# A change to a kernel

A Trainium2 kernel in raw Bass. Each change is traced through the code before it is run; then its result is given, and at the end why.

## The inputs

From the reference program:

~~~python
kernel_name = 'mk_lm_tower_d1_tok_ids1024_r4_90a37d'
~~~

The reference program's inputs, by name, type and shape:

~~~text
x: int32 [4, 2048]
L0_tok_weight: float32 [8000, 256]
L0_attn_Wd_q_w: float32 [256, 128]
L0_attn_Wd_q_b: float32 [128]
L0_attn_Wu_q_w: float32 [128, 256]
L0_attn_Wu_q_b: float32 [256]
L0_attn_Wq_r_w: float32 [128, 256]
L0_attn_Wq_r_b: float32 [256]
L0_attn_Wk_r_w: float32 [256, 256]
L0_attn_Wk_r_b: float32 [256]
L0_attn_Wd_kv_w: float32 [256, 128]
L0_attn_Wd_kv_b: float32 [128]
L0_attn_Wu_k_w: float32 [128, 256]
L0_attn_Wu_k_b: float32 [256]
L0_attn_Wu_v_w: float32 [128, 256]
L0_attn_Wu_v_b: float32 [256]
L0_attn_Wo_w: float32 [256, 256]
L0_attn_Wo_b: float32 [256]
L0_ffn_w_router: float32 [256, 32]
L0_ffn_w_gate: float32 [32, 256, 256]
L0_ffn_w_up: float32 [32, 256, 256]
L0_ffn_w_down: float32 [32, 256, 256]
~~~

## The kernel

This version passes the check below. Parts that the changes do not touch are left out, as marked.

~~~python
from contextlib import ExitStack
import numpy as np
# ... lines 3 to 8 stand in the diff
ALU = mybir.AluOpType
AX = mybir.AxisListType
P = 128
BATCH, SEQ, DM = 4, 2048, 256
T = BATCH * SEQ
HEADS, HD = 16, 16
LATENT = 128
EXPERTS, FF = 32, 256
CAP = -(-5 * T // (4 * EXPERTS))
# ... lines 18 to 20 left out
SCALE = float(1.0 / np.sqrt(np.float32(HEADS + LATENT + LATENT)))
CH = 512
CT = CH // P
CPB = SEQ // CH
# ... lines 25 to 33 stand in the diff
ROW = 2 * DM + 4
def semaphores(nc, ctx):
# ... lines 36 to 39 left out
    def sem(name):
        taken.append(nc.alloc_semaphore(name))
        return taken[-1]
    ctx.callback(clear)
    return sem
def phase_a(nc, dram, out):
    with ExitStack() as ctx:
        def sb(name, shape, dt=F32):
            return ctx.enter_context(nc.sbuf_tensor(name, shape, dt))
        sem = semaphores(nc, ctx)
        cos_sb = sb("cos_sb", [P, SEQ])
        sin_sb = sb("sin_sb", [P, SEQ])
        ident = sb("ident_a", [P, P])
# ... lines 53 to 69 left out
        normed_t = sb("normed_t", [P, 2, KD, CH])
        lat = sb("lat", [P, 2, 2, CH])
# ... lines 72 to 79 stand in the diff
        ps_r = ctx.enter_context(nc.psum_tensor("ps_r", [P, 4, CH], F32))
        ident_in = sem("ident_in_a")
# ... lines 82 to 84 left out
        rows_in = [sem(f"rows_in{i}") for i in range(4)]
# ... lines 86 to 98 left out
        rot_ps = [sem("rot_ps_q"), sem("rot_ps_k")]
        cont_ps = [sem("cont_ps_q"), sem("cont_ps_k")]
# ... lines 101 to 115 stand in the diff
            return b * (CPB // ring * n) + (k // ring) * n
        with nc.Block() as block:
            @block.sync
            def _(sp):
                for i in range(4):
                    sp.dma_start(ids[:, i, :], dram["ids"][i]).then_inc(ids_in[i], 16)
                sp.dma_start(ident[:], dram["ident"]).then_inc(ident_in, 16)
# ... lines 123 to 131 left out
                def chunk(b, k, last):
                    par = k % 2
# ... lines 134 to 137 left out
                    row = b * SEQ + k * CH
                    sp.wait_ge(rows_in[k], b * (16 * CT) + 16 * CT)
                    sp.dma_start(dram["emb"][bass.ds(row, CH)].rearrange("(t p) n -> p t n", p=P), emb[:, k]).then_inc(emb_out[k], 16)
                    sp.wait_ge(val_ok, after(b, k, 2))
                    for t in range(CT):
                        dst = dram["vext"][bass.ds(b * QUAD, QUAD), k * CH + t * P:k * CH + (t + 1) * P, :]
# ... lines 144 to 153 stand in the diff
                        chunk(b, k, False)
                for k in range(CPB):
                    chunk(BATCH - 1, k, True)
                for par in range(2):
                    sp.wait_ge(val_out[par], NCH // 2 * CT * 16)
                    sp.wait_ge(parts_out[par], NCH // 2 * STORES * 16)
# ... lines 160 to 162 left out
            def _(pool):
# ... lines 164 to 184 left out
                def chunk(b, k, last):
# ... lines 186 to 192 left out
                    pool.tensor_tensor(sums[:, 0, 0, :], terms[:, 0, 0, :], terms[:, 0, 1, :], ALU.subtract).then_inc(sums_ok[0], 1)
                    pool.tensor_tensor(sums[:, 0, 1, :], terms[:, 0, 2, :], terms[:, 0, 3, :], ALU.add).then_inc(sums_ok[0], 1)
# ... lines 195 to 203 stand in the diff
                    for k in range(CPB):
                        chunk(b, k, False)
                for k in range(CPB):
                    chunk(BATCH - 1, k, True)
            @block.tensor
            def _(pe):
                def transpose(b, k):
                    pe.wait_ge(norm_ok, after(b, k, CT))
                    pe.wait_ge(nt_ok, b * CPB + k)
                    for t in range(CT):
                        for d in range(KD):
                            last = pe.transpose(ps_t[:, d, t * P:(t + 1) * P], normed[:, t, d * P:(d + 1) * P], ident[:])
                    last.then_inc(trans_ok, 1)
# ... lines 217 to 223 left out
                def rotary(b, k, x):
# ... lines 225 to 229 left out
                    for eo in range(2):
                        cols = slice(eo * P, (eo + 1) * P)
# ... lines 232 to 254 left out
                def chunk(b, k, last):
                    more = not (last and k == CPB - 1)
                    nxt = (b, k + 1) if k + 1 < CPB else (b + 1, 0)
                    rotary(b, k, 0)
                    content(b, k, 0)
                    values(b, k)
                    if more:
                        transpose(*nxt)
                    rotary(b, k, 1)
                    if more:
                        pe.wait_ge(val_ok, after(b, k, 2))
                        latent(*nxt)
                    content(b, k, 1)
# ... lines 268 to 273 left out
            def _(act):
# ... lines 275 to 283 left out
                act.wait_ge(const_in, 16 * NCONST)
                copy_lat(0, 0)
# ... lines 286 to 294 stand in the diff
                    if more:
                        copy_nt(*nxt)
                    split(b, k, 0)
                    if more:
                        copy_lat(*nxt)
                    split(b, k, 1)
                with act.Fori(0, BATCH - 1) as b:
# ... lines 302 to 306 left out
            def _(dve):
# ... lines 308 to 320 left out
                def rope_terms(b, k, x):
                    pos = slice(k * CH, (k + 1) * CH)
# ... lines 323 to 325 left out
                    for n, (eo, tab) in enumerate(((0, cos_sb), (1, sin_sb), (1, cos_sb), (0, sin_sb))):
                        dve.scalar_tensor_tensor(terms[:, x, n, :], ps_r[:, eo, :], b_cols[:, 2 + 4 * x + eo:3 + 4 * x + eo],
                                                 tab[:, pos], ALU.add, ALU.mult).then_inc(terms_ok[x], 1)
# ... lines 329 to 342 stand in the diff
                normalise(0, 0)
                row_stats(0, 1)
                dve.wait_ge(stats_raw, 2 * CT)
                row_moments(0, 1)
# ... lines 347 to 358 stand in the diff
                        dve.wait_ge(val_ps, after(b, k, 2) - (1 - h))
                        dve.tensor_tensor(val[:, k % 2, 2 * h:2 * h + 2, :, 0:HD],
                                          ps_l[:, h, :].rearrange("p (t h d) -> p t h d", t=2, d=HD),
                                          bv_twice, ALU.add).then_inc(val_ok, 1)
# ... lines 363 to 367 left out
                    if ahead:
                        row_moments(*ahead)
# ... lines 370 to 438 stand in the diff
        rows_in = [sem("max_rows_in0"), sem("max_rows_in1")]
        pv_ok = [sem(f"pv_ok{i}") for i in range(SLOTS_PV)]
        weighted_ok = sem("weighted_ok")
        denom_in = [sem("denom_in0"), sem("denom_in1")]
        recip_ok = sem("recip_ok")
        recip_out = [sem("recip_out0"), sem("recip_out1")]
# ... lines 445 to 470 stand in the diff
                        load_queries(quad, par, qt, stacks_in[par])
                def load_vals(quad, par):
                    for half in range(2):
                        src = dram["vext"][bass.ds(quad, 1), half * (SEQ // 2):(half + 1) * (SEQ // 2)]
                        sp.dma_start(vals[:, par, half * (KT // 2):(half + 1) * (KT // 2)],
                                     src.rearrange("q (k p) n -> (q p) k n", p=P)).then_inc(vals_in[par], 16)
# ... lines 477 to 485 stand in the diff
                        row = VW * j + HD
                        sp.dma_start(denom[32 * j:32 * j + 32, lu % 2, :], weighted[row:row + 1, lu % 2, :].rearrange("a (p c) -> a p c", p=32)).then_inc(denom_in[lu % 2], 16)
                    sp.wait_ge(recip_ok, step * UNITS + lu + 1)
                    scratch = dram["recip"][lu % 2]
                    sp.dma_start(scratch.rearrange("j (p c) -> (j p) c", p=32), recip[:, lu % 2, :]).then_inc(recip_out[lu % 2], 16)
                    sp.wait_ge(recip_out[lu % 2], step * (UNITS // 2 * 16) + (lu // 2) * 16 + 16)
                    rows = scratch.rearrange("j (a t) -> j a t", a=1).to_broadcast([QUAD, VW, CH])
                    sp.dma_start(recip_rows[:, lu % 2, :], rows).then_inc(recip_in[lu % 2], 16)
                    sp.wait_ge(heads_ok, step * UNITS + lu + 1)
                    dst = dram["att"][bass.ds((step * 2 + lu // 4) * QUAD, QUAD), :, (lu % 4) * CH:(lu % 4 + 1) * CH]
                    sp.dma_start(dst.rearrange("a d t -> (a d) t"), heads_out[:, lu % 2, :]).then_inc(heads_out_done[lu % 2], 16)
                sp.dma_start(ident_f[:], dram["ident"]).then_inc(ident_in, 16)
                load_keys(0, 0, early_in)
                load_queries(0, 0, 0, early_in)
# ... lines 500 to 505 stand in the diff
                        q = lu // 4
                        if not (first and lu == 0):
                            finish(*((step, lu - 1) if lu else (step - 1, UNITS - 1)))
                        if lu % 4 == 0 and not (last and q == 1):
                            if not (first and q == 0):
                                sp.wait_ge(weighted_ok, step * UNITS + lu)
# ... lines 512 to 517 left out
                with sp.Fori(1, STEPS - 1) as step:
                    step_of(step, False, False)
                step_of(STEPS - 1, False, True)
                finish(STEPS - 1, UNITS - 1)
                for i in range(2):
# ... lines 523 to 542 stand in the diff
                    pool.tensor_tensor(heads_out[:, lu % 2, :], weighted[:, lu % 2, :], recip_rows[:, lu % 2, :], ALU.mult).then_inc(heads_ok, 1)
                def step_of(step, first, last):
                    for lu in range(UNITS):
                        if not (first and lu == 0):
                            normalise(*((step, lu - 1) if lu else (step - 1, UNITS - 1)))
                        if not (last and lu == UNITS - 1):
# ... lines 549 to 551 left out
                with pool.Fori(1, STEPS - 1) as step:
                    step_of(step, False, False)
                step_of(STEPS - 1, False, True)
                normalise(STEPS - 1, UNITS - 1)
            @block.tensor
# ... lines 557 to 598 stand in the diff
                            pe.wait_ge(vals_in[par], step * 32 + 32)
                    for j in range(QUAD):
                        mm = pe.matmul(ps_o[32 * j:32 * j + 32, :], vals[:, par, k, VW * j:VW * (j + 1)],
                                       probs[:, (n + j) % RING, :], start=k == 0, stop=k == KT - 1)
                    mm.then_inc(pv_ok[n // QUAD % SLOTS_PV], 1)
# ... lines 604 to 659 stand in the diff
                step_of(STEPS - 1, False, True)
                copy_weighted(STEPS - 1, UNITS - 1)
            @block.vector
# ... lines 663 to 679 stand in the diff
                    dve.wait_ge(recip_out[lu % 2], step * (UNITS // 2 * 16) + (lu // 2) * 16)
                    dve.reciprocal(recip[:, lu % 2, :], denom[:, lu % 2, :]).then_inc(recip_ok, 1)
                dve.wait_ge(ident_in, 16)
                dve.tensor_copy(ident[:], ident_f[:]).then_inc(ident_ok, 1)
# ... lines 684 to 695 stand in the diff
                    step_of(step, False, False)
                step_of(STEPS - 1, False, True)
                reciprocals(STEPS - 1, UNITS - 1)
EXPERT_RING = 4
class ExpertWeights:
    def __init__(self, nc, ctx):
        shape = [P, EXPERT_RING, 2 * KD, FF]
# ... lines 703 to 705 left out
        sem = semaphores(nc, ctx)
        self.gate_up_in = [sem(f"gate_up_in{i}") for i in range(EXPERT_RING)]
        self.down_in = [sem(f"down_in{i}") for i in range(EXPERT_RING)]
    def load(self, sp, dram, s, k):
        e = s * (2 * EXPERT_RING) + 2 * k
        for dst, name, done in ((self.gate, "w_gate", self.gate_up_in), (self.up, "w_up", self.gate_up_in), (self.down, "w_down", self.down_in)):
            src = dram[name][bass.ds(e, 2)].rearrange("e (d p) f -> p (e d) f", p=P)
            for h in range(2):
                sp.dma_start(dst[:, k, 2 * h:2 * h + 2], src[:, 2 * h:2 * h + 2]).then_inc(done[k], 16)
def phase_c(nc, dram, out, experts):
    NCONST = 6
    FAR = float(1 << 20)
    with ExitStack() as ctx:
        def sb(name, shape, dt=F32):
            return ctx.enter_context(nc.sbuf_tensor(name, shape, dt))
        sem = semaphores(nc, ctx)
        ident = sb("ident_c", [P, P])
# ... lines 723 to 741 left out
        rows = sb("rows_c", [P, CPB, CT, ROW])
# ... lines 743 to 752 left out
        places = sb("places", [P, 2, CT, EXPERTS])
        own_place = sb("own_place", [P, 2, CT, EXPERTS])
        place = sb("place", [P, 2, CT])
# ... lines 756 to 758 left out
        ps_p = ctx.enter_context(nc.psum_tensor("ps_p", [P, 2, CH], F32))
        ps_t = ctx.enter_context(nc.psum_tensor("ps_tc", [P, KD, CH], F32))
        ps_l = ctx.enter_context(nc.psum_tensor("ps_lc", [P, CT, EXPERTS], F32))
# ... lines 762 to 802 left out
        def after(b, k, n=1):
            return b * (CPB * n) + (k + 1) * n
        def before(b, k, n=1):
# ... lines 806 to 845 left out
                def chunk(b, k, last):
                    if not last:
                        sp.wait_ge(bias_ok, after(b, k))
                        load_emb(b + 1, k)
                    if not (last and k + 3 >= CPB):
                        load_next_heads(b, k + 1)
                    row = b * SEQ + k * CH
                    sp.wait_ge(base_ok, after(b, k))
                    sp.wait_ge(gate_ok, after(b, k))
                    sp.dma_start(dram["rows"][bass.ds(row, CH)].rearrange("(t p) n -> p t n", p=P), rows[:, k]).then_inc(rows_out[k], 16)
                    sp.dma_start(out[bass.ds(row, CH)].rearrange("(t p) n -> p t n", p=P), rows[:, k, :, DM:2 * DM]).then_inc(rows_out[k], 16)
                    if not (last and k + 3 >= CPB):
                        sp.wait_ge(scattered[(k - 1) % CPB], b * (16 * CT) + (16 * CT if k else 0))
                        load_tokens(*nxt(b, k, 3))
                    if last and k < EXPERT_RING:
                        experts.load(sp, dram, 0, k)
# ... lines 862 to 889 left out
                def chunk(b, k, last):
                    pool.wait_ge(token_in[k], b * 16 + 16)
                    pool.wait_ge(slot_ok, after(b, k))
                    if not (last and k + 2 >= CPB):
                        root(*nxt(b, k, 2))
                    if not (last and k + 3 >= CPB):
                        add_bias(*nxt(b, k, 3))
                    for t in range(CT):
                        pool.indirect_dma_start(
                            dram["slot_token"], bass.IndirectOffsetOnAxis(ap=slot[:, k, t:t + 1], axis=0),
                            token_no[:, k, t:t + 1], None, bounds_check=SLOTS - 1, oob_is_err=False).then_inc(scattered[k], 16)
# ... lines 901 to 913 left out
                def transpose(b, k):
                    pe.wait_ge(norm_ok, after(b, k, CT))
                    pe.wait_ge(trans_ok, before(b, k))
                    for t in range(CT):
                        for d in range(KD):
                            mm = pe.transpose(ps_t[:, d, t * P:(t + 1) * P], rows[:, k, t, d * P:(d + 1) * P], ident[:])
                    mm.then_inc(trans_ps, 1)
# ... lines 921 to 942 left out
                def chunk(b, k, last):
                    logits(b, k)
                    if not (last and k + 2 >= CPB):
                        project(*nxt(b, k, 2))
                    count(b, k)
                    if not (last and k == CPB - 1):
                        transpose(*nxt(b, k))
# ... lines 950 to 955 left out
                def chunk(b, k, last):
                    act.wait_ge(below_ok, after(b, k))
                    act.activation(expd[:, k % 2], below_top[:, k % 2], ACT.Exp).then_inc(exp_ok, 1)
                    if not (last and k == CPB - 1):
                        copy_t(*nxt(b, k))
# ... lines 961 to 1064 left out
def phase_d(nc, dram, out, experts):
    PAIRS_E = EXPERTS // 2
    RING = EXPERT_RING
    STEPS = PAIRS_E // RING
# ... lines 1069 to 1072 left out
    with ExitStack() as ctx:
        def sb(name, shape, dt=F32):
            return ctx.enter_context(nc.sbuf_tensor(name, shape, dt))
        sem = semaphores(nc, ctx)
        ident = sb("ident_d", [P, P])
        w_gate, w_up, w_down = experts.gate, experts.up, experts.down
        tokens = sb("tokens_d", [P, RING, NB], I32)
        rows = sb("rows_d", [P, RING, NB, ROW])
# ... lines 1081 to 1094 left out
        rows_in = [sem(f"rows_in_d{i}") for i in range(RING)]
# ... lines 1096 to 1105 left out
        def after(s, k, n=1):
            return s * (RING * n) + (k + 1) * n
        def before(s, k, n=1):
# ... lines 1109 to 1117 left out
        with nc.Block() as block:
# ... lines 1119 to 1170 left out
            def _(pe):
                def transpose(s, k):
                    pe.wait_ge(rows_in[k], s * (NB * 16) + NB * 16)
                    for i in range(NB):
                        b = NT * k + i // 2
                        if i % 2 == 0 and not (isinstance(s, int) and s == 0 and b < 2):
                            pe.wait_ge(trans_ok, s * (RING * NT) + b - 1)
                        for d in range(KD):
                            mm = pe.transpose(ps_t[b % 2][:, d, i % 2 * P:(i % 2 + 1) * P], rows[:, k, i, d * P:(d + 1) * P], ident[:])
                        if i % 2 or i == NB - 1:
                            mm.then_inc(trans_ps, 1)
                def gate_up(s, k, e):
                    for bank, w, done, free in ((ps_g, w_gate, gate_ps, silu_ok), (ps_u, w_up, up_ps, hidden_ok)):
                        for m in range(2):
                            pe.wait_ge(free, s * (4 * RING) + 4 * k + 2 * e)
                            for d in range(KD):
                                by_half = rows_t[:, k % 2, d, :].rearrange("p (b e c) -> p b e c", e=2, c=HALF)
                                mm = pe.matmul(bank[m][:, 0:CAP], w[:, k, KD * e + d, m * P:(m + 1) * P],
                                               by_half[:, :, e, :], start=d == 0, stop=d == KD - 1)
                            mm.then_inc(done, 1)
                def down(s, k, i):
                    n = NB * k + i
                    pe.wait_ge(result_ok[n % 2], s * (RING * NB // 2) + n // 2)
                    for e in range(2):
                        pe.wait_ge(hidden_ok, s * (4 * RING) + 4 * k + 2 * e + 2)
                        for f in range(FF // P):
                            mm = pe.matmul(ps_y[n % 2][e * HALF:(e + 1) * HALF, 0:DM], hidden[:, k % 2, e, f, i * HALF:(i + 1) * HALF],
# ... lines 1198 to 1213 left out
            def _(act):
                def copy_t(s, k):
                    for i in range(NT):
                        b = NT * k + i
                        cols = min(2 * P, PS - 2 * P * i)
# ... lines 1219 to 1233 left out
            def _(dve):
# ... lines 1235 to 1241 left out
                def add(s, k, i):
# ... lines 1243 to 1245 left out
                    dve.scalar_tensor_tensor(result[:, k % 2, i, :], ps_y[n % 2][:, 0:DM], rows[:, k, i, 2 * DM:2 * DM + 1],
                                             rows[:, k, i, DM:2 * DM], ALU.mult, ALU.add).then_inc(result_ok[n % 2], 1)
                def pair(s, k, last):
                    multiply(s, k, 0)
                    multiply(s, k, 1)
                    for i in range(NB):
# ... lines 1252 to 1257 stand in the diff
        phase_b(nc, dram, out)
    with ExitStack() as ctx:
        if "C" in phases:
            experts = ExpertWeights(nc, ctx)
# ... lines 1262 to 1270 left out
def laid_out(inputs):
# ... lines 1272 to 1275 left out
    cols = [a("Wd_q_b"), a("Wd_kv_b")]
# ... lines 1277 to 1290 left out
def program(nc, arrays, phases="ABCD"):
    dram = {}
    for name, array in arrays.items():
        dt = I32 if array.dtype == np.int32 else F32
        dram[name] = nc.dram_tensor(f"in_{name}", array.shape, dt, kind="ExternalInput").ap()
    dram["qk"] = [nc.dram_tensor(f"split_{x}", (BATCH * HEADS, PARTS, 2, HD // 2, SEQ), BF16, kind="Internal").ap() for x in "qk"]
    dram["vext"] = nc.dram_tensor("vext", (QUADS, SEQ, QUAD * VW), F32, kind="Internal").ap()
    dram["emb"] = nc.dram_tensor("emb_rows", (T, DM), F32, kind="Internal").ap()
    dram["att"] = nc.dram_tensor("att", (BATCH * HEADS, VW, SEQ), F32, kind="Internal").ap()
    dram["recip"] = nc.dram_tensor("recip_rows_dram", (2, QUAD, CH), F32, kind="Internal").ap()
    dram["rows"] = nc.dram_tensor("rows", (T, ROW), F32, kind="Internal").ap()
    dram["slot_token"] = nc.dram_tensor("slot_token", (SLOTS, 1), I32, kind="Internal").ap()
# ... lines 1303 to 1313 left out
~~~

## The check

Each version is built for the chip and then run in the instruction-level simulator with its race detector on. The run must end, and the outputs must be finite and agree with the reference within bounds. A version can fail by a data race, a semaphore race, a deadlock, NaN or inf, wrong values, a read of memory that it has not written, or a refusal by the build. The simulator fills memory that was never written with NaN and refuses most reads of bytes that still belong to an earlier tile. The race detector takes semaphore waits and drains, with what follows from them, as order. Queue order serves between TensorE's matmuls and transposes, except in the row-tile case below; on another engine it does not order a compute instruction's write after an earlier compute instruction's read, whatever the distance. It also counts as data races, when nothing orders them, two engines on one PSUM bank and 32-partition quadrant, reads included; two matmuls from different row tiles of one tiling mode into one bank and quadrant; and two Pool instructions in which different Q7 cores both read or both write the same 16 partitions, the cores being counted from each operand's start partition. A wait on an engine's compute instruction covers its earlier compute instructions. Most reads of SBUF or PSUM bytes last written under another tensor's name are refused, padding included.

## Change 1, to the kernel above

~~~diff
--- before.py
+++ after.py
@@ -3,6 +3,7 @@
 import concourse.bass as bass
 from concourse import mybir
 F32 = mybir.dt.float32
+F32R = mybir.dt.float32r
 BF16 = mybir.dt.bfloat16
 I32 = mybir.dt.int32
 ACT = mybir.ActivationFunctionType
@@ -25,9 +26,10 @@
 NCH = T // CH
 KD = DM // P
 PARTS = 3
-PAIRS = [(0, 0), (0, 1), (0, 2), (1, 0), (1, 1), (2, 0)]
-SROWS = len(PAIRS) * HD
+HALVES = 2
+SROWS = 3 * HD
 MROWS = SROWS + PARTS
+BASE = P // 2
 QUAD = 4
 QUADS = BATCH * HEADS // QUAD
 VW = 2 * HD
@@ -72,8 +74,7 @@
         terms = sb("terms", [P, 2, 4, CH])
         sums = sb("sums", [P, 2, 2, CH])
         full = sb("full", [P, 2, 2, CH])
-        rest = sb("rest", [P, 2, 2, CH])
-        parts = sb("parts", [P, 2, 2, PARTS, 2, CH], BF16)
+        parts = sb("parts", [P, 2, 2, HALVES, 2, CH])
         val = sb("val", [P, 2, CT, HEADS, VW])
         ps_t = ctx.enter_context(nc.psum_tensor("ps_t", [P, KD, CH], F32))
         ps_l = ctx.enter_context(nc.psum_tensor("ps_l", [P, 2, CH], F32))
@@ -101,15 +102,13 @@
         terms_ok = [sem("terms_ok_q"), sem("terms_ok_k")]
         sums_ok = [sem("sums_ok_q"), sem("sums_ok_k")]
         full_ok = [sem("full_ok_q"), sem("full_ok_k")]
-        part1_ok = [sem("part1_ok_q"), sem("part1_ok_k")]
-        rest_ok = [sem("rest_ok_q"), sem("rest_ok_k")]
-        part2_ok = [sem("part2_ok_q"), sem("part2_ok_k")]
-        part3_ok = [sem("part3_ok_q"), sem("part3_ok_k")]
+        high_ok = [sem("high_ok_q"), sem("high_ok_k")]
+        low_ok = [sem("low_ok_q"), sem("low_ok_k")]
         parts_out = [sem("parts_out0"), sem("parts_out1")]
         val_out = [sem("val_out0"), sem("val_out1")]
         emb_out = [sem(f"emb_out{i}") for i in range(4)]
         NCONST = 9
-        STORES = 2 * 2 * PARTS
+        STORES = 2 * 2 * HALVES
         def after(b, k, n=1):
             return b * (CPB * n) + (k + 1) * n
         def uses(b, k, n, ring=2):
@@ -144,10 +143,10 @@
                         sp.dma_start(dst.rearrange("q p n -> p q n"),
                                      val[:, par, t].rearrange("p (q j) n -> p q (j n)", q=QUAD)).then_inc(val_out[par], 16)
                     for x in range(2):
-                        sp.wait_ge(part3_ok[x], after(b, k))
-                        for g in range(PARTS):
+                        sp.wait_ge(low_ok[x], after(b, k))
+                        for g in range(HALVES):
                             for eo in range(2):
-                                dst = dram["qk"][x][bass.ds(b * HEADS, HEADS), g, eo, :, k * CH:(k + 1) * CH]
+                                dst = dram["halves"][x][bass.ds(b * HEADS, HEADS), g, eo, :, k * CH:(k + 1) * CH]
                                 sp.dma_start(dst, parts[:, par, x, g, eo, :]).then_inc(parts_out[par], 16)
                 with sp.Fori(0, BATCH - 1) as b:
                     for k in range(CPB):
@@ -195,9 +194,8 @@
                     if ahead:
                         gather(*ahead)
                     for x in range(2):
-                        pool.wait_ge(part1_ok[x], after(b, k))
-                        pool.wait_ge(part3_ok[x], b * CPB + k)
-                        pool.tensor_tensor(rest[:, x], full[:, x], parts[:, k % 2, x, 0], ALU.subtract).then_inc(rest_ok[x], 1)
+                        pool.wait_ge(high_ok[x], after(b, k))
+                        pool.tensor_tensor(parts[:, k % 2, x, 1].bitcast(F32R), full[:, x], parts[:, k % 2, x, 0], ALU.subtract).then_inc(low_ok[x], 1)
                     if not (last and k + 2 >= CPB):
                         root(*((b, k + 2) if k + 2 < CPB else (b + 1, k + 2 - CPB)))
                 with pool.Fori(0, BATCH - 1) as b:
@@ -286,9 +284,7 @@
                 def split(b, k, x):
                     act.wait_ge(full_ok[x], after(b, k, 2))
                     act.wait_ge(parts_out[k % 2], uses(b, k, STORES * 16))
-                    act.activation(parts[:, k % 2, x, 0], full[:, x], ACT.Copy).then_inc(part1_ok[x], 1)
-                    act.wait_ge(rest_ok[x], after(b, k))
-                    act.activation(parts[:, k % 2, x, 1], rest[:, x], ACT.Copy).then_inc(part2_ok[x], 1)
+                    act.activation(parts[:, k % 2, x, 0].bitcast(F32R), full[:, x], ACT.Copy).then_inc(high_ok[x], 1)
                 def chunk(b, k, last):
                     more = not (last and k == CPB - 1)
                     nxt = (b, k + 1) if k + 1 < CPB else (b + 1, 0)
@@ -329,14 +325,10 @@
                 def add_content(b, k, x):
                     dve.wait_ge(cont_ps[x], after(b, k))
                     dve.wait_ge(sums_ok[x], after(b, k, 2))
-                    dve.wait_ge(rest_ok[x], b * CPB + k)
+                    dve.wait_ge(low_ok[x], b * CPB + k)
                     for eo in range(2):
                         dve.scalar_tensor_tensor(full[:, x, eo, :], ps_r[:, 2 + eo, :], b_cols[:, 4 + 4 * x + eo:5 + 4 * x + eo],
                                                  sums[:, x, eo, :], ALU.add, ALU.add).then_inc(full_ok[x], 1)
-                def third(b, k, x):
-                    dve.wait_ge(part2_ok[x], after(b, k))
-                    dve.tensor_tensor(parts[:, k % 2, x, 2], rest[:, x], parts[:, k % 2, x, 1],
-                                      ALU.subtract).then_inc(part3_ok[x], 1)
                 row_stats(0, 0)
                 dve.wait_ge(stats_raw, CT)
                 row_moments(0, 0)
@@ -347,12 +339,10 @@
                 dve.wait_ge(const_in, 16 * NCONST)
                 dve.wait_ge(tables_in, 32)
                 dve.wait_ge(ones_set, 1)
-                def chunk(b, k, first, last):
+                def chunk(b, k, last):
                     rope_terms(b, k, 0)
                     if not (last and k == CPB - 1):
                         normalise(*((b, k + 1) if k + 1 < CPB else (b + 1, 0)))
-                    if not (first and k == 0):
-                        third(*((b, k - 1) if k else (b - 1, CPB - 1)), 1)
                     add_content(b, k, 0)
                     dve.wait_ge(val_out[k % 2], uses(b, k, CT * 16))
                     for h in range(2):
@@ -370,69 +360,93 @@
                     dve.wait_ge(terms_ok[1], after(b, k, 4))
                     dve.tensor_tensor(sums[:, 1, 0, :], terms[:, 1, 0, :], terms[:, 1, 1, :], ALU.subtract).then_inc(sums_ok[1], 1)
                     dve.tensor_tensor(sums[:, 1, 1, :], terms[:, 1, 2, :], terms[:, 1, 3, :], ALU.add).then_inc(sums_ok[1], 1)
-                    third(b, k, 0)
                     add_content(b, k, 1)
                 bv_twice = b_v[:].rearrange("p (a h d) -> p a h d", a=1, d=HD).to_broadcast([P, 2, HEADS, HD])
+                with dve.Fori(0, BATCH - 1) as b:
+                    for k in range(CPB):
+                        chunk(b, k, False)
                 for k in range(CPB):
-                    chunk(0, k, True, False)
-                with dve.Fori(1, BATCH - 1) as b:
-                    for k in range(CPB):
-                        chunk(b, k, False, False)
-                for k in range(CPB):
-                    chunk(BATCH - 1, k, False, True)
-                third(BATCH - 1, CPB - 1, 1)
+                    chunk(BATCH - 1, k, True)
 def phase_b(nc, dram, out):
     UNITS = 2 * (SEQ // CH)
     KT = SEQ // P
-    TILES = UNITS * KT * QUAD
+    QT = CH // P
+    KC = SEQ // 512
+    GROUPS = UNITS * KT
+    TILES = GROUPS * QUAD
     PER_UNIT = KT * QUAD
+    HP = QUAD // 2
+    MAXIMA = GROUPS * 2
+    MAX_UNIT = HP * QT * KC
     STEPS = QUADS // 2
-    LEAD = PER_UNIT + 16
+    LEAD = MAX_UNIT + 8
+    LAG = 2
     BANKS = 3
     RING = 16
     SLOTS_PV = RING // QUAD
-    QT = CH // P
-    KC = SEQ // 512
+    TURN = 14
+    def places(last):
+        order = []
+        for n in range(TILES):
+            lu, k, j = n // PER_UNIT, n // QUAD % KT, n % QUAD
+            if k == TURN and j == 0 and not (last and lu == UNITS - 1):
+                order.append(("turn", lu + 1))
+            order.append(("tile", n))
+        bank_of, uses_before, turn_before, turn_bank = {}, {}, {}, {}
+        used, latest = [0] * BANKS, [None] * BANKS
+        for place, (kind, i) in enumerate(order):
+            bank = place % BANKS
+            if kind == "turn":
+                turn_bank[i] = bank, used[bank]
+                latest[bank] = i
+            else:
+                bank_of[i], uses_before[i], turn_before[i] = bank, used[bank], latest[bank]
+                used[bank] += 1
+                latest[bank] = None
+        return bank_of, uses_before, turn_before, turn_bank, used
+    PLACES = [places(False), places(True)]
+    PER_BANK = PLACES[0][4]
     with ExitStack() as ctx:
         def sb(name, shape, dt=F32):
             return ctx.enter_context(nc.sbuf_tensor(name, shape, dt))
         sem = semaphores(nc, ctx)
-        keys = sb("keys", [P, 2, QUAD, SEQ], BF16)
-        queries = sb("queries", [P, 2, SEQ // CH, QUAD, CH], BF16)
+        keys = sb("keys", [P, 2, HP, SEQ])
+        queries = sb("queries", [P, 2, SEQ // CH, HP, CH])
         vals = sb("vals", [P, 2, KT, QUAD * VW])
         probs = sb("probs", [P, RING, CH])
-        max_parts = sb("max_parts", [P, 2, PER_UNIT])
-        neg_max = sb("neg_max", [P, 2, QUAD * QT])
-        neg_rest = sb("neg_rest", [P, 2, 2, QUAD * QT])
-        neg_split = sb("neg_split", [P, 2, PARTS, QUAD * QT], BF16)
-        neg_rows = sb("neg_rows", [PARTS * QUAD * QT, 2, P], BF16)
+        max_parts = sb("max_parts", [P, 2, 2, HP, QT, KC])
+        neg_max = sb("neg_max", [P, 2, 2, HP * QT])
+        neg_rest = sb("neg_rest", [P, 2, 2, HP * QT])
+        neg_split = sb("neg_split", [P, 2, 2, PARTS, HP * QT], BF16)
+        neg_rows = sb("neg_rows", [PARTS * QUAD * QT, 2, P])
         ident = sb("ident_b", [P, P], BF16)
         ident_f = sb("ident_bf", [P, P])
-        zeros = sb("zeros_b", [P, QUAD * QT])
+        zeros = sb("zeros_b", [P, 2, HP * QT])
+        ones = sb("ones_b", [PARTS, SEQ])
         weighted = sb("weighted", [P, 2, CH])
         denom = sb("denom", [P, 2, QUAD * CH // P])
         recip = sb("recip", [P, 2, QUAD * CH // P])
         recip_rows = sb("recip_rows", [P, 2, CH])
         heads_out = sb("heads_out", [P, 2, CH])
+        ps_m = [ctx.enter_context(nc.psum_tensor(f"ps_m{i}", [P, 2, CH], F32)) for i in range(2)]
         ps_s = [ctx.enter_context(nc.psum_tensor(f"ps_s{i}", [P, CH], F32)) for i in range(BANKS)]
-        ps_m = [ctx.enter_context(nc.psum_tensor(f"ps_m{i}", [P, CH], F32)) for i in range(BANKS)]
         ps_o = ctx.enter_context(nc.psum_tensor("ps_o", [P, CH], F32))
-        ps_n = ctx.enter_context(nc.psum_tensor("ps_n", [P, 1024], BF16))
+        keys_r, queries_r = keys[:].bitcast(F32R), queries[:].bitcast(F32R)
         ident_in = sem("ident_in")
         ident_ok = sem("ident_ok")
         ones_ok = sem("ones_ok")
+        ones_in = sem("ones_in")
         stacks_in = [sem("stacks_in0"), sem("stacks_in1")]
         vals_in = [sem("vals_in0"), sem("vals_in1")]
         early_in = sem("early_in")
         scores_ok = sem("scores_ok")
         probs_ok = [sem(f"probs_ok{i}") for i in range(BANKS)]
         maxima_ps = sem("maxima_ps")
-        maxima_ok = [sem(f"maxima_ok{i}") for i in range(BANKS)]
+        maxima_ok = [sem(f"maxima_ok{i}") for i in range(2)]
         neg_ok = sem("neg_ok")
         neg_1 = sem("neg_1")
         neg_r1 = sem("neg_r1")
         neg_2 = sem("neg_2")
-        neg_r2 = sem("neg_r2")
         split_ok = sem("split_ok")
         rows_ps = sem("rows_ps")
         rows_ok = sem("rows_ok")
@@ -445,26 +459,28 @@
         recip_in = [sem("recip_in0"), sem("recip_in1")]
         heads_ok = sem("heads_ok")
         heads_out_done = [sem("heads_out_done0"), sem("heads_out_done1")]
-        LOADS = (3 + len(PAIRS) * SEQ // CH) * 16
-        EARLY = (3 + len(PAIRS)) * 16
-        def total(ring):
-            return [len(range(i, TILES, ring)) for i in range(ring)]
-        per_bank = total(BANKS)
-        lead_uses = [len(range(i, LEAD, BANKS)) for i in range(BANKS)]
+        KEY_LOADS = 4 * 16
+        QUERY_LOADS = 4 * 16
+        EARLY = KEY_LOADS + QUERY_LOADS
+        LOADS = KEY_LOADS + SEQ // CH * QUERY_LOADS
+        ROW_LOADS = 2 * 16
         with nc.Block() as block:
             @block.sync
             def _(sp):
+                def heads(x, quad, h):
+                    src = dram["halves"][x][bass.ds(quad * QUAD, QUAD)].rearrange("(p h) g e i t -> h (g e i) p t", h=2)
+                    return src[h]
                 def load_keys(quad, par, done):
-                    src = dram["qk"][1][bass.ds(quad * QUAD, QUAD)].rearrange("j g e i t -> (g e i) j t")
-                    row = 0
-                    for n in (3, 2, 1):
-                        sp.dma_start(keys[row:row + n * HD, par], src[0:n * HD]).then_inc(done, 16)
-                        row += n * HD
+                    for h in range(2):
+                        src, row = heads(1, quad, h), BASE * h
+                        sp.dma_start(keys[row:row + 2 * HD, par], src).then_inc(done, 16)
+                        sp.dma_start(keys[row + 2 * HD:row + 3 * HD, par], src[0:HD]).then_inc(done, 16)
                 def load_queries(quad, par, qt, done):
-                    src = dram["qk"][0][bass.ds(quad * QUAD, QUAD)].rearrange("j g e i t -> (g e i) j t")
-                    for row, (part, _) in enumerate(PAIRS):
-                        sp.dma_start(queries[row * HD:(row + 1) * HD, par, qt],
-                                     src[part * HD:(part + 1) * HD, :, qt * CH:(qt + 1) * CH]).then_inc(done, 16)
+                    cols = slice(qt * CH, (qt + 1) * CH)
+                    for h in range(2):
+                        src, row = heads(0, quad, h), BASE * h
+                        sp.dma_start(queries[row:row + HD, par, qt], src[0:HD, :, cols]).then_inc(done, 16)
+                        sp.dma_start(queries[row + HD:row + 3 * HD, par, qt], src[:, :, cols]).then_inc(done, 16)
                 def load_stacks(quad, par):
                     load_keys(quad, par, stacks_in[par])
                     for qt in range(SEQ // CH):
@@ -477,9 +493,10 @@
                 def max_rows(step, lu):
                     par, qt = (lu // 4) % 2, lu % 4
                     sp.wait_ge(rows_ok, step * UNITS + lu + 1)
-                    for r in range(PARTS):
-                        dst = queries[SROWS + r:SROWS + r + 1, par, qt].rearrange("p j (t q) -> p (j t) q", q=P)
-                        sp.dma_start(dst, neg_rows[r * QUAD * QT:(r + 1) * QUAD * QT, lu % 2, :]).then_inc(rows_in[lu % 2], 16)
+                    for h in range(2):
+                        row = BASE * h + SROWS
+                        dst = queries[row:row + PARTS, par, qt].rearrange("r p (t q) -> r (p t) q", q=P)
+                        sp.dma_start(dst, neg_rows[h * PARTS * HP * QT:(h + 1) * PARTS * HP * QT, lu % 2, :]).then_inc(rows_in[lu % 2], 16)
                 def finish(step, lu):
                     sp.wait_ge(weighted_ok, step * UNITS + lu + 1)
                     for j in range(QUAD):
@@ -500,6 +517,12 @@
                 for qt in range(1, SEQ // CH):
                     load_queries(0, 0, qt, stacks_in[0])
                 load_vals(0, 0)
+                sp.wait_ge(ones_ok, 2)
+                for h in range(2):
+                    row = BASE * h + SROWS
+                    for par in range(2):
+                        for p in range(HP):
+                            sp.dma_start(keys[row:row + PARTS, par, p], ones[:]).then_inc(ones_in, 16)
                 max_rows(0, 0)
                 def step_of(step, first, last):
                     for lu in range(UNITS):
@@ -523,20 +546,19 @@
                     sp.wait_ge(heads_out_done[i], STEPS * UNITS // 2 * 16)
             @block.gpsimd
             def _(pool):
+                pool.memset(ones[:], 1.0).then_inc(ones_ok, 1)
                 pool.memset(zeros[:], 0.0).then_inc(ones_ok, 1)
-                pool.wait_ge(ones_ok, 1)
-                pool.memset(keys[SROWS:MROWS], 1.0).then_inc(ones_ok, 1)
                 pool.wait_ge(ones_ok, 2)
                 def split(step, lu):
                     par, n = lu % 2, step * UNITS + lu + 1
                     pool.wait_ge(neg_ok, n)
-                    pool.tensor_tensor(neg_split[:, par, 0], neg_max[:, par], zeros[:], ALU.add).then_inc(neg_1, 1)
+                    pool.tensor_tensor(neg_split[:, par, :, 0], neg_max[:, par], zeros[:], ALU.add).then_inc(neg_1, 1)
                     pool.wait_ge(neg_1, n)
-                    pool.tensor_tensor(neg_rest[:, par, 0], neg_max[:, par], neg_split[:, par, 0], ALU.subtract).then_inc(neg_r1, 1)
+                    pool.tensor_tensor(neg_rest[:, par], neg_max[:, par], neg_split[:, par, :, 0], ALU.subtract).then_inc(neg_r1, 1)
                     pool.wait_ge(neg_r1, n)
-                    pool.tensor_tensor(neg_split[:, par, 1], neg_rest[:, par, 0], zeros[:], ALU.add).then_inc(neg_2, 1)
+                    pool.tensor_tensor(neg_split[:, par, :, 1], neg_rest[:, par], zeros[:], ALU.add).then_inc(neg_2, 1)
                     pool.wait_ge(neg_2, n)
-                    pool.tensor_tensor(neg_split[:, par, 2], neg_rest[:, par, 0], neg_split[:, par, 1], ALU.subtract).then_inc(split_ok, 1)
+                    pool.tensor_tensor(neg_split[:, par, :, 2], neg_rest[:, par], neg_split[:, par, :, 1], ALU.subtract).then_inc(split_ok, 1)
                 def normalise(step, lu):
                     pool.wait_ge(recip_in[lu % 2], step * (UNITS // 2 * 16) + (lu // 2) * 16 + 16)
                     pool.wait_ge(heads_out_done[lu % 2], step * (UNITS // 2 * 16) + (lu // 2) * 16)
@@ -557,42 +579,52 @@
             def _(pe):
                 def maximum(step, n):
                     m = n + LEAD
-                    lu, g = m // PER_UNIT, m % PER_UNIT
+                    lu, g = m // MAX_UNIT, m % MAX_UNIT
                     par, qt = (lu // 4) % 2, lu % 4
-                    j, t, c = g // (QT * KC), g // KC % QT, g % KC
-                    if n < 0:
-                        bank, used = m % BANKS, m // BANKS
-                    else:
-                        bank, used = n % BANKS, step * per_bank[n % BANKS] + (lead_uses[n % BANKS] + n // BANKS)
-                    if not (n < 0 and m < BANKS):
-                        pe.wait_ge(maxima_ok[bank], used)
+                    p, t, c = g // (QT * KC), g // KC % QT, g % KC
+                    if not (n < 0 and m < 2):
+                        pe.wait_ge(maxima_ok[m % 2], step * (MAXIMA // 2) + m // 2)
                     if g == 0 and qt == 0:
                         if n == -LEAD:
                             pe.wait_ge(early_in, EARLY)
                         else:
                             pe.wait_ge(stacks_in[par], step * LOADS + (lu // 8 + 1) * LOADS - (0 if par else EARLY))
-                    if n == PER_UNIT - LEAD:
+                    if n == MAX_UNIT - LEAD:
                         pe.wait_ge(stacks_in[0], LOADS - EARLY)
-                    pe.matmul(ps_m[bank][:], queries[0:SROWS, par, qt, j, t * P:(t + 1) * P],
-                              keys[0:SROWS, par, j, c * 512:(c + 1) * 512], start=True, stop=True).then_inc(maxima_ps, 1)
-                def may_turn(step, lu):
+                    for h in range(2):
+                        rows = slice(BASE * h, BASE * h + SROWS)
+                        mm = pe.matmul(ps_m[m % 2][:, h, :], queries_r[rows, par, qt, p, t * P:(t + 1) * P],
+                                       keys_r[rows, par, p, c * 512:(c + 1) * 512], start=True, stop=True)
+                    mm.then_inc(maxima_ps, 1)
+                def may_turn(step, lu, uses):
                     pe.wait_ge(split_ok, step * UNITS + lu + 1)
                     pe.wait_ge(rows_ok, step * UNITS + lu)
-                def turn(step, lu):
-                    pe.transpose(ps_n[0:PARTS * QUAD * QT, 0:P], neg_split[:, lu % 2].rearrange("p a b -> p (a b)"), ident[:]).then_inc(rows_ps, 1)
-                def scores(step, n):
-                    lu, k, j = n // PER_UNIT, n // QUAD % KT, n % QUAD
+                    if uses is not None:
+                        bank, before = uses
+                        pe.wait_ge(probs_ok[bank], step * PER_BANK[bank] + before)
+                def turn(lu, bank):
+                    pe.transpose(ps_s[bank][:].bitcast(BF16)[0:PARTS * QUAD * QT, 0:P], neg_split[:, lu % 2].rearrange("p h r b -> p (h r b)"), ident[:]).then_inc(rows_ps, 1)
+                def score_pair(step, n, at, first):
+                    lu, k, p = n // PER_UNIT, n // QUAD % KT, n % QUAD // 2
                     par, qt = (lu // 4) % 2, lu % 4
-                    pe.wait_ge(probs_ok[n % BANKS], step * per_bank[n % BANKS] + n // BANKS)
+                    bank_of, uses_before, turn_before = at[0:3]
+                    for i in (n, n + 1):
+                        pe.wait_ge(probs_ok[bank_of[i]], step * PER_BANK[bank_of[i]] + uses_before[i])
+                        if turn_before[i] is not None:
+                            pe.wait_ge(rows_ok, step * UNITS + turn_before[i] + 1)
+                    if first and n <= BANKS - 1 <= n + 1:
+                        pe.wait_ge(rows_ok, 1)
                     if n % PER_UNIT == 0:
-                        pe.wait_ge(rows_in[lu % 2], step * (UNITS // 2 * PARTS * 16) + (lu // 2 + 1) * PARTS * 16)
-                    pe.matmul(ps_s[n % BANKS][:], keys[0:MROWS, par, j, k * P:(k + 1) * P],
-                              queries[0:MROWS, par, qt, j, :], start=True, stop=True).then_inc(scores_ok, 1)
-                def weigh(step, n):
+                        pe.wait_ge(rows_in[lu % 2], step * (UNITS // 2 * ROW_LOADS) + (lu // 2 + 1) * ROW_LOADS)
+                    for h in range(2):
+                        rows = slice(BASE * h, BASE * h + MROWS)
+                        pe.matmul(ps_s[bank_of[n + h]][:], keys_r[rows, par, p, k * P:(k + 1) * P],
+                                  queries_r[rows, par, qt, p, :], start=True, stop=True).then_inc(scores_ok, 1)
+                def weigh(step, n, at):
                     lu, k = n // PER_UNIT, n // QUAD % KT
                     par = (lu // 4) % 2
-                    last_tile = n + QUAD - 1
-                    pe.wait_ge(probs_ok[last_tile % BANKS], step * per_bank[last_tile % BANKS] + last_tile // BANKS + 1)
+                    bank = at[0][n + QUAD - 1]
+                    pe.wait_ge(probs_ok[bank], step * PER_BANK[bank] + at[1][n + QUAD - 1] + 1)
                     if k == 0:
                         pe.wait_ge(weighted_ok, step * UNITS + lu)
                         if lu % 4 == 0:
@@ -604,56 +636,63 @@
                 pe.wait_ge(ident_ok, 1)
                 for n in range(-LEAD, 0):
                     maximum(0, n)
-                    if n == PER_UNIT - LEAD + 8:
-                        may_turn(0, 0)
-                        turn(0, 0)
-                pe.wait_ge(ones_ok, 2)
+                    if n == -1:
+                        may_turn(0, 0, None)
+                        turn(0, BANKS - 1)
+                pe.wait_ge(ones_in, 2 * 2 * HP * 16)
                 def step_of(step, first, last):
+                    at = PLACES[1 if last else 0]
                     for n in range(0, TILES, QUAD):
                         lu, k = n // PER_UNIT, n // QUAD % KT
-                        turns = k == 14 and not (last and lu == UNITS - 1)
+                        turns = k == TURN and not (last and lu == UNITS - 1)
                         if turns:
-                            may_turn(step, lu + 1)
-                        for i in range(QUAD):
-                            scores(step, n + i)
-                            if turns and i == 0:
-                                turn(step, lu + 1)
-                            if not (last and n + i + LEAD >= TILES):
-                                maximum(step, n + i)
-                        if n:
-                            weigh(step, n - QUAD)
+                            may_turn(step, lu + 1, at[3][lu + 1])
+                        more = not (last and n // 2 + LEAD >= MAXIMA)
+                        if more:
+                            maximum(step, n // 2)
+                        if turns:
+                            turn(lu + 1, at[3][lu + 1][0])
+                        score_pair(step, n, at, first)
+                        if n >= LAG * QUAD:
+                            weigh(step, n - LAG * QUAD, at)
                         elif not first:
-                            weigh(step - 1, TILES - QUAD)
+                            weigh(step - 1, TILES + n - LAG * QUAD, PLACES[0])
+                        if more:
+                            maximum(step, n // 2 + 1)
+                        score_pair(step, n + 2, at, first)
                 step_of(0, True, False)
                 with pe.Fori(1, STEPS - 1) as step:
                     step_of(step, False, False)
                 step_of(STEPS - 1, False, True)
-                weigh(STEPS - 1, TILES - QUAD)
+                for n in range(TILES - LAG * QUAD, TILES, QUAD):
+                    weigh(STEPS - 1, n, PLACES[1])
             @block.scalar
             def _(act):
-                def copy_rows(step, lu):
+                def copy_rows(step, lu, bank):
                     act.wait_ge(rows_ps, step * UNITS + lu + 1)
-                    act.wait_ge(rows_in[lu % 2], step * (UNITS // 2 * PARTS * 16) + (lu // 2) * PARTS * 16)
-                    act.activation(neg_rows[:, lu % 2, :], ps_n[0:PARTS * QUAD * QT, 0:P], ACT.Copy).then_inc(rows_ok, 1)
+                    act.wait_ge(rows_in[lu % 2], step * (UNITS // 2 * ROW_LOADS) + (lu // 2) * ROW_LOADS)
+                    act.activation(neg_rows[:, lu % 2, :], ps_s[bank][:].bitcast(BF16)[0:PARTS * QUAD * QT, 0:P], ACT.Copy).then_inc(rows_ok, 1)
                 def copy_weighted(step, lu):
                     act.wait_ge(pv_ok[SLOTS_PV - 1], step * (TILES // RING) + (lu + 1) * (PER_UNIT // RING))
                     act.wait_ge(heads_ok, step * UNITS + lu - 1) if not (isinstance(step, int) and step == 0 and lu < 2) else None
                     act.activation(weighted[:, lu % 2, :], ps_o[:], ACT.Copy).then_inc(weighted_ok, 1)
-                copy_rows(0, 0)
+                copy_rows(0, 0, BANKS - 1)
                 def step_of(step, first, last):
+                    at = PLACES[1 if last else 0]
                     for n in range(TILES):
                         lu, k, j = n // PER_UNIT, n // QUAD % KT, n % QUAD
-                        act.wait_ge(scores_ok, step * TILES + n + 1)
-                        if j == 0:
-                            act.wait_ge(pv_ok[n // QUAD % SLOTS_PV], step * (TILES // RING) + n // RING)
-                        act.activation(probs[:, n % RING, :], ps_s[n % BANKS][:], ACT.Exp, scale=SCALE).then_inc(probs_ok[n % BANKS], 1)
-                        if k == 14 and j == 0 and not (last and lu == UNITS - 1):
-                            copy_rows(step, lu + 1)
-                        if k == 1 and j == 0:
+                        bank = at[0][n]
+                        if k == TURN and j == 0 and not (last and lu == UNITS - 1):
+                            copy_rows(step, lu + 1, at[3][lu + 1][0])
+                        if k == 1 and j == 2:
                             if lu:
                                 copy_weighted(step, lu - 1)
                             elif not first:
                                 copy_weighted(step - 1, UNITS - 1)
+                        act.wait_ge(scores_ok, step * TILES + n + 1)
+                        if j == 0:
+                            act.wait_ge(pv_ok[n // QUAD % SLOTS_PV], step * (TILES // RING) + n // RING)
+                        act.activation(probs[:, n % RING, :], ps_s[bank][:], ACT.Exp, scale=SCALE).then_inc(probs_ok[bank], 1)
                 step_of(0, True, False)
                 with act.Fori(1, STEPS - 1) as step:
                     step_of(step, False, False)
@@ -663,17 +702,16 @@
             def _(dve):
                 def reduce_max(step, n):
                     m = n + LEAD
-                    lu, g = m // PER_UNIT, m % PER_UNIT
-                    bank = (m if n < 0 else n) % BANKS
-                    dve.wait_ge(maxima_ps, step * TILES + m + 1)
-                    dve.tensor_reduce(max_parts[:, lu % 2, g:g + 1], ps_m[bank][:], AX.X, ALU.max).then_inc(maxima_ok[bank], 1)
-                    if g == PER_UNIT - 1:
-                        used = lead_uses[bank] if n >= 0 else 0
-                        base = (m if n < 0 else n) // BANKS + 1 + used
-                        dve.wait_ge(maxima_ok[bank], step * per_bank[bank] + base)
+                    lu, g = m // MAX_UNIT, m % MAX_UNIT
+                    p, t, c = g // (QT * KC), g // KC % QT, g % KC
+                    dve.wait_ge(maxima_ps, step * MAXIMA + m + 1)
+                    dve.tensor_reduce(max_parts[:, lu % 2, :, p, t, c], ps_m[m % 2][:], AX.X, ALU.max).then_inc(maxima_ok[m % 2], 1)
+                    if g == MAX_UNIT - 1:
+                        dve.wait_ge(maxima_ok[m % 2], step * (MAXIMA // 2) + m // 2 + 1)
                         if not (isinstance(step, int) and step * UNITS + lu < 2):
                             dve.wait_ge(split_ok, step * UNITS + lu - 1)
-                        dve.tensor_reduce(neg_max[:, lu % 2, :], max_parts[:, lu % 2, :].rearrange("p (a c) -> p a c", c=KC),
+                        dve.tensor_reduce(neg_max[:, lu % 2].rearrange("p h b -> p (h b)"),
+                                          max_parts[:, lu % 2].rearrange("p h a t c -> p (h a t) c"),
                                           AX.X, ALU.max, negate=True).then_inc(neg_ok, 1)
                 def reciprocals(step, lu):
                     dve.wait_ge(denom_in[lu % 2], step * (UNITS // 2 * QUAD * 16) + (lu // 2 + 1) * QUAD * 16)
@@ -684,12 +722,12 @@
                 for n in range(-LEAD, 0):
                     reduce_max(0, n)
                 def step_of(step, first, last):
-                    for n in range(TILES):
-                        lu, k, j = n // PER_UNIT, n // QUAD % KT, n % QUAD
+                    for n in range(MAXIMA):
+                        lu, g = n // MAX_UNIT, n % MAX_UNIT
                         prev = None if first and lu == 0 else (step, lu - 1) if lu else (step - 1, UNITS - 1)
-                        if not (last and n + LEAD >= TILES):
+                        if not (last and n + LEAD >= MAXIMA):
                             reduce_max(step, n)
-                        if prev and k == 5 and j == 0:
+                        if prev and g == 12:
                             reciprocals(*prev)
                 step_of(0, True, False)
                 with dve.Fori(1, STEPS - 1) as step:
@@ -1252,6 +1290,7 @@
                         add(s, k, i)
                 loops(dve, pair)
 def build(nc, dram, out, phases="ABCD"):
+    dram["halves"] = [nc.dram_tensor(f"halves_{x}", (BATCH * HEADS, HALVES, 2, HD // 2, SEQ), F32, kind="Internal").ap() for x in "qk"]
     if "A" in phases:
         phase_a(nc, dram, out)
     if "B" in phases:
~~~

### Trace

1. The hunks, in order.
- `F32R`, `HALVES`, `SROWS`=48, `MROWS`=51 and `BASE`=64 are set; `PAIRS` goes.
- Phase A: `rest` goes; `parts` becomes fp32 `[P,2,2,2,2,CH]`; `high_ok`/`low_ok` replace four semaphore pairs; `STORES` is 8.
- SP stores to `dram["halves"]`; Pool writes the low half; ACT writes the high half; DVE loses `third`.
- Phase B: `places` tables; fp32 `keys`/`queries` with two heads stacked at partitions 0 and 64; `ps_m` becomes two 2-bank tensors; `ps_n` goes; `ones` arrives by DMA.
- New load counts, `max_rows`, Pool split, PE loop (`LAG`=2), ACT loop, DVE loop.
- `build` declares `halves`.

2. Space. `parts` was 24 KiB and `rest` 8 KiB; new `parts` is 16·512·4 = 32 KiB, so phase A is unchanged. In phase B, `keys` is 2·2·2048·4 = 32 KiB as before, `queries` stays 32 KiB, and `ones` adds 8 KiB. The large tensors (`keys` 32, `queries` 32, `vals` 16, `probs` 32, `ones` 8, three of 4) total 132 KiB. PSUM: `ps_m` 4 banks, `ps_s` 3, `ps_o` 1, which is exactly 8.

3. Phase A chain. ACT waits `full_ok` for 2 per chunk and `parts_out`, then writes high. Pool waits `high_ok` and writes `full` minus high. SP waits `low_ok`, which implies high. Eight DMAs per chunk match `STORES`. DVE rewrites `full` only after `low_ok[x] >= b*CPB+k`, and Pool's write follows ACT's read through `high_ok`. Closed.

4. Waits lost with `third`. It waited on `part2_ok`, which also ordered earlier DVE reads. Is `sums[:, 1]` now overwritten without order after `add_content(b,k-1,1)` read it? The write is preceded by `dve.wait_ge(terms_ok[1], after(b, k, 4))`; those increments come from DVE instructions later than that read, so the wait covers it. `terms[:, 1]` is read by the sums, and `add_content` itself waits for both `sums_ok[1]`. Pool's write to `sums[:, 0]` has its preceding waits left out; `third` for x=0 ran later and was not what a Pool wait named. Nothing printed breaks.

5. Loads. `"(p h) g e i t -> h (g e i) p t"` gives `[2][32, 2, 2048]`, head j = 2p+h. Keys hold high, low, high; queries hold high, high, low. Products are hh, hl·lh, as wanted (query high with key low, query low with key high). Four DMAs for keys and four per query tile: `EARLY`=128, `LOADS`=64+4·64=320. `stacks_in[0]` first gets 3·64=192=`LOADS-EARLY`, matching the wait at n=-8 (m=32, unit 1). Unit 8 waits step·320+640-128; correct.

6. Row 48..50 and 112..114. `ones` is set by Pool, SP waits `ones_ok` for 2, then 2·2·2=8 DMAs make `ones_in` 128; PE waits 2·2·2·16=128 before scores. The key loads touch rows 0..47 and 64..111 only, so the ones survive later quads. `max_rows` copies 24 rows `[24,128]` into `[3,8,128]`; the passing store of `[128,512]` into `[16,8,512]` shows that such regrouping is taken. Transposed row order is h·24+r·8+p·4+t, which the destination walks equally.

7. Maxima. `MAX_UNIT`=32, `MAXIMA`=256, `LEAD`=40. At group (lu,k) PE makes two. Slot m%2 waits step·128+m//2: m=2 waits for 1, step 1 m=40 for 148. Each half h always uses its own bank of `ps_m`, so one row tile per bank. DVE reduces `[P,2,512]` into `max_parts[:, lu%2, :, p, t, c]`, `[P,2]`; the final reduction waits for its own last reduce. The reuse of `max_parts` two units later follows PE instructions that waited on later DVE reduces. Unit u completes at m=32u+31, i.e. unit u-1, k=11, before the turn at k=14.

8. Pool split. Each stage waits for the previous one; shapes are `[P,2,8]` throughout. Does stage one overwrite `neg_split` of unit u-2 before PE transposed it? `neg_ok` for u follows `maxima_ps` counts later than turn(u-2) at unit u-3, k=14, on PE; ordered.

9. Bank table. A non-last step has 512 tiles and 8 turns, 520 places, which is not a multiple of 3: tile 511 (place 519) and the next step's tile 0 both use bank 0. Does the count break? Tile 0 waits `step*PER_BANK[0]+0`, all earlier uses of bank 0, so it is only a stall. After the last turn, before tile 504, eight tiles follow, so every bank clears `latest` within the step. The lead turn uses bank 2; tile 2 waits `rows_ok` 1 through `n <= BANKS-1 <= n+1`.

10. A turn, by hand. Turn at place p, tile n at p+1, n+1 at p+2, n+2 in the turn's bank, n+3 after tile n. `may_turn` waits for exp of n-3; the pair n,n+1 waits for exp of n-2 and n-1, which ACT does before `copy_rows`. Tile n+2 waits `rows_ok >= step*8+lu+2`, given by that copy. Scores from alternate row tiles reuse a bank, but only after `probs_ok`, which ACT raises after `scores_ok`. The PSUM collision and row-tile hazards described by the Trainium skill's PSUM page are therefore held off by semaphores.

11. Lagged weigh and deadlock. Group G weighs G-2, after the first pair. ACT for G needs weigh(G-4), already issued in G-2. At step start, weigh(504) runs at n=0 and weigh(508) at n=4, before tiles 6,7. ACT copies `weighted` at k=1, j=2, i.e. before tile 6, needing weigh(508), which needs only exp 511. Tiles 6,7 then need exp 3 and 4, already done. Weigh of k=0 runs in group k=2 and needs that copy. DVE reciprocals at g=12 (k=6) come after it. No cycle. Ending: two trailing weighs, then the last copy.

12. Row semaphore. `ROW_LOADS`=32 per unit; PE waits step·128+(lu//2+1)·32, ACT waits one less use. Both agree.

13. Operand legality. fp32r matmuls read `keys_r`, `queries_r` at rows 0 and 64, the starts the Trainium skill's TensorE page allows. Halves were rounded when written; `neg_rows` are bf16 values and ones are exact. The loads are declared F32 and reread as F32R; whether the builder demands a rounding producer across DMA, the Trainium skill does not say. Accuracy: hh+hl+lh drops only low·low.

14. Weighing. Every printed count and order closes. The riskiest new access is the transpose into a `ps_s` bank shared with scores; it is closed by `pe.wait_ge(probs_ok[bank], ...)` before and the `rows_ok` wait after. The remaining doubt is a build rule on F32R operands, which no printed line shows. The forecast is a pass.

Verdict before the run: it passes the check (chance of passing: 76 in 100).

### Result

The version passed the check. It also gave the right result on a Trainium2 chip.

## Why change 1 passed

A near version was refused by the build:

~~~text
ValueError: only gpsimd can initiate dmas that cast (dtypes that differ, or float32r to float32r), but attempted to cast in_=AP(tensor=SBTensorHandle(name='parts', shape=VecI64([128, 2, 2, 2, 2, 512]), dtype=dt.float32r, base_partition=0, manual_sbuf_range=None, manual_base_name=None, donated_from=None), offset=0, ap=[[8192, 128], [1, 512]], const_val=None, runtime_checks=(), dep_tracking_offset=None) to out=AP(tensor=DRamTensorHandle(name='halves_q', shape=VecI64([64, 2, 2, 8, 2048]), dtype=dt.float32r, base_partition=0, manual_sbuf_range=None, manual_base_name=None, donated_from=None), offset=RuntimeValue(val=BinaryOp(left=RuntimeValue(val=BinaryOp(left=RuntimeValue(val=RegisterHandles(han [cut]
~~~

From that version to this one (the hunks that bear on the fault; 2 others are left out):

~~~diff
--- before.py
+++ after.py
@@ -75,5 +75,5 @@
         sums = sb("sums", [P, 2, 2, CH])
         full = sb("full", [P, 2, 2, CH])
-        parts = sb("parts", [P, 2, 2, HALVES, 2, CH], F32R)
+        parts = sb("parts", [P, 2, 2, HALVES, 2, CH])
         val = sb("val", [P, 2, CT, HEADS, VW])
         ps_t = ctx.enter_context(nc.psum_tensor("ps_t", [P, KD, CH], F32))
@@ -196,5 +196,5 @@
                     for x in range(2):
                         pool.wait_ge(high_ok[x], after(b, k))
-                        pool.tensor_tensor(parts[:, k % 2, x, 1], full[:, x], parts[:, k % 2, x, 0].bitcast(F32), ALU.subtract).then_inc(low_ok[x], 1)
+                        pool.tensor_tensor(parts[:, k % 2, x, 1].bitcast(F32R), full[:, x], parts[:, k % 2, x, 0], ALU.subtract).then_inc(low_ok[x], 1)
                     if not (last and k + 2 >= CPB):
                         root(*((b, k + 2) if k + 2 < CPB else (b + 1, k + 2 - CPB)))
@@ -285,5 +285,5 @@
                     act.wait_ge(full_ok[x], after(b, k, 2))
                     act.wait_ge(parts_out[k % 2], uses(b, k, STORES * 16))
-                    act.activation(parts[:, k % 2, x, 0], full[:, x], ACT.Copy).then_inc(high_ok[x], 1)
+                    act.activation(parts[:, k % 2, x, 0].bitcast(F32R), full[:, x], ACT.Copy).then_inc(high_ok[x], 1)
                 def chunk(b, k, last):
                     more = not (last and k == CPB - 1)
@@ -411,6 +411,6 @@
             return ctx.enter_context(nc.sbuf_tensor(name, shape, dt))
         sem = semaphores(nc, ctx)
-        keys = sb("keys", [P, 2, HP, SEQ], F32R)
-        queries = sb("queries", [P, 2, SEQ // CH, HP, CH], F32R)
+        keys = sb("keys", [P, 2, HP, SEQ])
+        queries = sb("queries", [P, 2, SEQ // CH, HP, CH])
         vals = sb("vals", [P, 2, KT, QUAD * VW])
         probs = sb("probs", [P, RING, CH])
@@ -419,9 +419,9 @@
         neg_rest = sb("neg_rest", [P, 2, 2, HP * QT])
         neg_split = sb("neg_split", [P, 2, 2, PARTS, HP * QT], BF16)
-        neg_rows = sb("neg_rows", [PARTS * QUAD * QT, 2, P], F32R)
+        neg_rows = sb("neg_rows", [PARTS * QUAD * QT, 2, P])
         ident = sb("ident_b", [P, P], BF16)
         ident_f = sb("ident_bf", [P, P])
         zeros = sb("zeros_b", [P, 2, HP * QT])
-        ones = sb("ones_b", [PARTS, SEQ], F32R)
+        ones = sb("ones_b", [PARTS, SEQ])
         weighted = sb("weighted", [P, 2, CH])
         denom = sb("denom", [P, 2, QUAD * CH // P])
@@ -432,4 +432,5 @@
         ps_s = [ctx.enter_context(nc.psum_tensor(f"ps_s{i}", [P, CH], F32)) for i in range(BANKS)]
         ps_o = ctx.enter_context(nc.psum_tensor("ps_o", [P, CH], F32))
+        keys_r, queries_r = keys[:].bitcast(F32R), queries[:].bitcast(F32R)
         ident_in = sem("ident_in")
         ident_ok = sem("ident_ok")
@@ -593,6 +594,6 @@
                     for h in range(2):
                         rows = slice(BASE * h, BASE * h + SROWS)
-                        mm = pe.matmul(ps_m[m % 2][:, h, :], queries[rows, par, qt, p, t * P:(t + 1) * P],
-                                       keys[rows, par, p, c * 512:(c + 1) * 512], start=True, stop=True)
+                        mm = pe.matmul(ps_m[m % 2][:, h, :], queries_r[rows, par, qt, p, t * P:(t + 1) * P],
+                                       keys_r[rows, par, p, c * 512:(c + 1) * 512], start=True, stop=True)
                     mm.then_inc(maxima_ps, 1)
                 def may_turn(step, lu, uses):
@@ -618,6 +619,6 @@
                     for h in range(2):
                         rows = slice(BASE * h, BASE * h + MROWS)
-                        pe.matmul(ps_s[bank_of[n + h]][:], keys[rows, par, p, k * P:(k + 1) * P],
-                                  queries[rows, par, qt, p, :], start=True, stop=True).then_inc(scores_ok, 1)
+                        pe.matmul(ps_s[bank_of[n + h]][:], keys_r[rows, par, p, k * P:(k + 1) * P],
+                                  queries_r[rows, par, qt, p, :], start=True, stop=True).then_inc(scores_ok, 1)
                 def weigh(step, n, at):
                     lu, k = n // PER_UNIT, n // QUAD % KT
@@ -1288,5 +1291,5 @@
                 loops(dve, pair)
 def build(nc, dram, out, phases="ABCD"):
-    dram["halves"] = [nc.dram_tensor(f"halves_{x}", (BATCH * HEADS, HALVES, 2, HD // 2, SEQ), F32R, kind="Internal").ap() for x in "qk"]
+    dram["halves"] = [nc.dram_tensor(f"halves_{x}", (BATCH * HEADS, HALVES, 2, HD // 2, SEQ), F32, kind="Internal").ap() for x in "qk"]
     if "A" in phases:
         phase_a(nc, dram, out)
~~~

The easiest place to break was the element type on the DMA path from `parts` to `halves`. SP issues `sp.dma_start(dst, parts[:, par, x, g, eo, :])`, and SP may not start a casting DMA. The DMA skill page says that casts belong to GpSimd and that a float32r destination always casts; the message says the same: "float32r to float32r" counts.

The near version declared `parts` with `F32R` and `halves` with `F32R`, and the message names exactly that pair, `parts` to `halves_q`, both float32r. It also declared `keys`, `queries`, `neg_rows` and `ones` as `F32R`; the SP DMAs into or out of them likely would have been refused next (not run).

In this version all of those are F32, so every such DMA is F32 to F32. The type F32R appears only on compute operands: `parts[...].bitcast(F32R)` as the output of ACT and Pool, and `keys_r`, `queries_r` as matmul operands.

The rest holds by counts: every transpose but the lead one, whose bank is still unused, enters a `ps_s` bank after `pe.wait_ge(probs_ok[bank], ...)`, and the bank's next scores wait for `rows_ok`.

The trace in hindsight. The bank and semaphore counts of steps 5 to 12 hold when recounted. Step 13 came nearest to the decisive point but asked about a rounding producer, not about the DMA cast rule; the skill does state that rule.

Step 4 is false in "was not what a Pool wait named": the removed line `pool.wait_ge(part3_ok[x], b * CPB + k)` named `third` for both x. Step 4 also left `sums[:, 0]` on left-out lines, though printed ones help: Pool's `high_ok[0]` wait follows ACT's `full_ok` wait, hence DVE's read.

Step 13's rounding and "drops only low·low" rest on an assumed F32R behaviour. The result settles that the build takes these F32R views and that accuracy suffices, on the chip too.

To carry over. When a change brings in float32r matmul operands, check the type at both ends of every SP or ACT DMA, since a float32r destination counts as a cast that only GpSimd may issue; here, where `keys` and `queries` are loaded only from Internal DRAM and SBUF tensors, keeping the storage F32 and bitcasting to float32r only on compute operands avoided it.
